# A change to a kernel

A Trainium2 kernel in raw Bass. Each change is traced through the code before it is run; then its result is given, and at the end why.

## The inputs

From the reference program:

~~~python
kernel_name = 'mk_flamingo_gated_d4_seqx_r8_74ab02'
~~~

The reference program's inputs, by name, type and shape:

~~~text
x: float32 [32, 128, 128]
ctx_2048: float32 [32, 128, 256]
itok_Bx1_68_817: int32 [32, 1]
mask_BxS2_fk1: float32 [32, 128]
mask_BxS2_if0: int32 [32, 128]
g_xattn: float32 [4]
g_ffn: float32 [4]
L0_xattn_W_src: float32 [256, 256]
L0_xattn_b_src: float32 [256]
L0_xattn_W_tgt: float32 [128, 128]
L0_xattn_b_tgt: float32 [128]
L0_xattn_W_out: float32 [128, 256]
L0_xattn_b_out: float32 [128]
L0_ffn_W_gate: float32 [128, 8]
L0_ffn_b_gate: float32 [8]
L0_ffn_W1: float32 [8, 128, 128]
L0_ffn_b1: float32 [8, 128]
L0_ffn_W2: float32 [8, 128, 128]
L0_ffn_b2: float32 [8, 128]
L1_xattn_W_in: float32 [128, 128]
L1_xattn_b_in: float32 [128]
L1_xattn_g_res: float32 [128]
L1_xattn_g_init: float32 [256]
L1_ffn_router_w: float32 [128, 16]
L1_ffn_wg_r: float32 [16, 128, 32]
L1_ffn_wu_r: float32 [16, 128, 32]
L1_ffn_wd_r: float32 [16, 32, 128]
L1_ffn_wg_s: float32 [2, 128, 64]
L1_ffn_wu_s: float32 [2, 128, 64]
L1_ffn_wd_s: float32 [2, 64, 128]
L2_xattn_Wq: float32 [128, 1024]
L2_xattn_Wkv: float32 [256, 2048]
L2_xattn_null_kv: float32 [2, 64]
L2_xattn_Wout: float32 [1024, 128]
L2_xattn_ln_scale: float32 [128]
L2_xattn_ln_bias: float32 [128]
L2_ffn_attention_mask: float32 [4, 1, 512, 512]
L2_ffn_position_ids: int32 [4, 512]
L2_ffn_router_w: float32 [128, 1]
L2_ffn_router_b: float32 [1]
L2_ffn_wq: float32 [128, 128]
L2_ffn_wk: float32 [128, 128]
L2_ffn_wv: float32 [128, 128]
L2_ffn_wo: float32 [128, 128]
L2_ffn_w1: float32 [128, 512]
L2_ffn_w2: float32 [512, 128]
L2_ffn_ln1: float32 [128]
L2_ffn_ln2: float32 [128]
L3_xattn_b: float32 [128]
L3_ffn_W_exp: float32 [128, 512]
L3_ffn_b_exp: float32 [512]
L3_ffn_up_weights: float32 [9, 256, 2, 2]
L3_ffn_up_bias: float32 [512]
L3_ffn_down_weights: float32 [9, 256, 2, 2]
L3_ffn_W_con: float32 [512, 128]
L3_ffn_b_con: float32 [128]
L3_ffn_down_bias: float32 [128]
~~~

## The kernel

This version passes the check below. Parts that the changes do not touch are left out, as marked.

~~~python
from contextlib import ExitStack
import concourse.bass as bass
from concourse import mybir
F32 = mybir.dt.float32
BF16 = mybir.dt.bfloat16
I32 = mybir.dt.int32
U32 = mybir.dt.uint32
ALU = mybir.AluOpType
ACT = mybir.ActivationFunctionType
AX = mybir.AxisListType
P = 128
NB = 32
D = 128
DC = 256
G4 = 4
# ... lines 16 to 22 left out
SEL = 16
KEEP = 15
def done(n):
    return n + BASE
def bc(ap, shape):
    return ap.broadcast_to(shape)
def setup_block(nc, K, A):
    with ExitStack() as c:
        def sb(name, shape, dt=F32):
            return c.enter_context(nc.sbuf_tensor(name, shape, dt))
        def sem(name):
            return c.enter_context(nc.semaphore(name))
# ... lines 35 to 125 left out
def ln_statistics(nc, K, v, chain):
# ... lines 127 to 140 left out
class Attention:
    def __init__(self, nc, c, tag, groups, seqs, first, extra, psum_steps, shared=()):
        self.groups, self.seqs, self.tag = groups, seqs, tag
        self.units = seqs * groups
        self.turns = NB // seqs
        self.sched, self.copies_first = [], []
        for i in range(first, first + self.units):
            steps, others = [], []
            for kind, j in (("T", i), ("S", i + 2), ("V", i - 1)):
                unit = j % self.units
# ... lines 151 to 159 left out
        def sem(name):
            return c.enter_context(nc.semaphore(f"{tag}_{name}"))
        self.scores_ready = sem("scores_ready")
        self.max_ready = sem("max_ready")
        self.shifted = sem("shifted")
        self.exp_ready = sem("exp_ready")
        self.turned = sem("turned")
        self.turned_copied = sem("turned_copied")
        self.summed = sem("summed")
        self.recip_ready = sem("recip_ready")
        self.null_ready = sem("null_ready")
        self.weighed = sem("weighed")
        self.normed = sem("normed")
        self.ln_chain = sem("ln_chain")
        self.rstd_ready = sem("rstd_ready")
        self.centred_ready = sem("centred_ready")
        self.xn_ready = sem("xn_ready")
        self.wait_carried = sem("wait_carried")
        self.x_done = sem("x_done")
        self.j_steps = [(ahead, s) for ahead, s in self.sched if s[0] in psum_steps]
        assert len(self.j_steps) % 2 == 0
        self.j_ready = {s: sem(f"ready_{s}") for s in psum_steps}
        self.copied = {s: sem(f"copied_{s}") for s in psum_steps}
        self.shared = shared
    def run(self, engine, step_of, copies_first=False):
        sched = self.copies_first if copies_first else self.sched
        for ahead, step in sched:
# ... lines 187 to 191 left out
        for ahead, step in sched:
            if not ahead:
                step_of(self.turns - 1, step)
    def unit(self, it, k, g):
        return self.units * it + self.groups * k + g
    def j_index(self, kind, k):
        return [s for _, s in self.j_steps].index((kind, k))
    def j_bank(self, kind, k):
        return self.j_index(kind, k) % 2
# ... lines 201 to 214 left out
        return done((2 if kind in self.shared else 1) * n)
def start_counts(engine, sems):
    for s in sems:
        engine.sem_inc(s, BASE)
class Buffers:
    pass
def attn_buffers(nc, c, tag):
    def sb(name, shape, dt=F32):
        return c.enter_context(nc.sbuf_tensor(f"{tag}_{name}", shape, dt))
    B = Buffers()
    B.shift = sb("shift", [P, 2, 4])
    B.exp = sb("exp", [P, 2, 4, P])
    B.expT = sb("expT", [P, 2, 4, P])
    B.max = sb("max", [P, 2, 4])
    B.rec = sb("rec", [P, 2, 4])
    B.null = sb("null", [P, 4, 4])
    B.sum = sb("sum", [P, 2, 4])
    return B
def pe_turn(nc, K, pe, a, B, it, k, g, ready):
    u = a.unit(it, k, g)
    s = (a.groups * k + g) % 2
    pe.wait_ge(ready, done(u + 1))
    pe.wait_ge(a.turned_copied, done(u - 1))
    for h in range(4):
        m = nc.tensor.transpose(K.T[:, s, h * P:(h + 1) * P], B.exp[:, s, h, :], K.w["ident"][:, :])
    m.then_inc(a.turned, 1)
def pe_values(nc, K, pe, a, B, it, k, g, values, width):
    u = a.unit(it, k, g)
    s = (a.groups * k + g) % 2
    pe.wait_ge(a.turned_copied, done(u + 1))
    pe.wait_ge(a.normed, done(u - 1))
    for h in range(4):
        m = nc.tensor.matmul(K.O[:, s, h * width:(h + 1) * width], B.expT[:, s, h, :], values(h),
                             start=True, stop=True)
    m.then_inc(a.summed, 1)
def dve_shift(nc, K, v, a, B, it, k, g, scale, clamp=False):
    u = a.unit(it, k, g)
    s = (a.groups * k + g) % 2
    scores = K.S[:, s, :].rearrange("p (h k) -> p h k", h=4)
    v.wait_ge(a.scores_ready, done(u + 1))
    v.wait_ge(a.exp_ready, done(u - 1))
    nc.vector.tensor_reduce(B.max[:, s, :], scores, AX.X, ALU.max).then_inc(a.max_ready, 1)
    v.wait_ge(a.max_ready, done(u + 1))
    if clamp:
        nc.vector.tensor_scalar(B.shift[:, s, :], B.max[:, s, :], 0.0, -scale, ALU.max, ALU.mult).then_inc(a.shifted, 1)
    else:
        nc.vector.tensor_scalar(B.shift[:, s, :], B.max[:, s, :], -scale, None, ALU.mult).then_inc(a.shifted, 1)
def act_exp(nc, K, act, a, B, it, k, g, scale, null=False):
    u = a.unit(it, k, g)
    s = (a.groups * k + g) % 2
    act.wait_ge(a.shifted, done(u + 1))
    if null:
        act.wait_ge(a.weighed, done(u - 3))
        nc.scalar.activation(B.null[:, g, :], B.shift[:, s, :], ACT.Exp).then_inc(a.null_ready, 1)
    act.wait_ge(a.turned, done(u - 1))
    for h in range(4):
        sums = {"accum_out": B.sum[:, s, h:h + 1]} if null else {}
        m = nc.scalar.activation(B.exp[:, s, h, :], K.S[:, s, h * P:(h + 1) * P], ACT.Exp, bias=B.shift[:, s, h:h + 1],
                                 scale=scale, **sums)
    m.then_inc(a.exp_ready, 1)
def act_copy_turned(nc, K, act, a, B, it, k, g):
    u = a.unit(it, k, g)
    s = (a.groups * k + g) % 2
    act.wait_ge(a.turned, done(u + 1))
    act.wait_ge(a.summed, done(u - 1))
    nc.scalar.copy(B.expT[:, s, :, :], K.T[:, s, :].rearrange("p (h k) -> p h k", h=4)).then_inc(a.turned_copied, 1)
def dve_norm(nc, K, v, a, B, it, k, g, out, width):
    u = a.unit(it, k, g)
    s = (a.groups * k + g) % 2
    o = K.O[:, s, 0:4 * width].rearrange("p (h w) -> p h w", h=4)
    v.wait_ge(a.summed, done(u + 1))
    nc.vector.reciprocal(B.rec[:, s, :].unsqueeze(2), o[:, :, width - 1:width]).then_inc(a.recip_ready, 1)
    v.wait_ge(a.recip_ready, done(u + 1))
    nc.vector.tensor_tensor(out, o[:, :, 0:width - 1], bc(B.rec[:, s, :].unsqueeze(2), [P, 4, width - 1]),
                            ALU.mult).then_inc(a.normed, 1)
def pool_rstd(nc, K, pool, ln_chain, rstd_ready):
    pool.wait_ge(ln_chain, 7)
    for own in (slice(0, G4), slice(G4, NB)):
        nc.gpsimd.tensor_tensor(K.rstd[:, own], K.var[:, own], K.neg_half[:, own], ALU.pow).then_inc(rstd_ready, 1)
def pool_normalise(nc, K, pool, a, xn, turn, k):
    b = a.seqs * turn + k
    own = bass.ds(b, 1)
    if k == 0:
        seqs = bass.ds(b, a.seqs)
        nc.gpsimd.tensor_tensor(K.rstd[:, seqs], K.var[:, seqs], K.neg_half[:, 0:a.seqs], ALU.pow).then_inc(a.rstd_ready, 1)
    pool.wait_ge(a.copied["x"], done(b - 1))
    pool.sem_inc(a.wait_carried, 1)
    nc.gpsimd.tensor_tensor(xn[:, k % 2, :], K.x[:, b, :], bc(K.mean[:, own], [P, D]), ALU.subtract).then_inc(a.centred_ready, 1)
    if k == 0:
        pool.wait_ge(a.rstd_ready, done(turn + 1))
    pool.wait_ge(a.centred_ready, done(b + 1))
    pool.sem_inc(a.wait_carried, 1)
# ... lines 307 to 492 stand in the diff
        turn(2 * pair + 1, 1, False)
    turn(TURNS4 - 2, 0, False)
    turn(TURNS4 - 1, 1, True)
def normalise4(nc, K, v, it, xn, xn_ready, used):
    v.wait_ge(used, done(it))
    for j in range(G4):
        b = 4 * it + j
        n = nc.vector.tensor_scalar(xn[:, j, :], K.x[:, b, :], K.mean[:, bass.ds(b, 1)], K.rstd[:, bass.ds(b, 1)],
                                    ALU.subtract, ALU.mult)
    n.then_inc(xn_ready, 1)
TOP2_STEPS = 5
def top2_buffers(sb, experts):
    return {"value": sb("top_value", [P, G4, 8]), "index": sb("top_index", [P, G4, 8], U32), "place": sb("top_place", [P, G4, 2]),
            "equal": sb("top_equal", [P, G4, 2, experts]), "chosen": sb("top_chosen", [P, G4, experts])}
def top2(nc, K, v, top, score, experts, at, step, carried):
    v.sem_inc(carried, 1)
    for j in range(G4):
        m = nc.vector.max(top["value"][:, j, :], score[:, j, :])
    m.then_inc(step, 1)
    v.wait_ge(step, at(1))
    v.sem_inc(carried, 1)
    for j in range(G4):
        m = nc.vector.max_index(top["index"][:, j, :], top["value"][:, j, :], score[:, j, :])
    m.then_inc(step, 1)
    v.wait_ge(step, at(2))
    nc.vector.tensor_copy(top["place"][:, :, :], top["index"][:, :, 0:2]).then_inc(step, 1)
    v.wait_ge(step, at(3))
    shape = [P, 2, experts]
    for j in range(G4):
        m = nc.vector.tensor_tensor(top["equal"][:, j, :, :], bc(K.w["iota_row"][:, 0:experts].unsqueeze(1), shape),
                                    bc(top["place"][:, j, :].unsqueeze(2), shape), ALU.is_equal)
    m.then_inc(step, 1)
    v.wait_ge(step, at(4))
    nc.vector.tensor_tensor(top["chosen"][:, :, :], top["equal"][:, :, 0, :], top["equal"][:, :, 1, :], ALU.add).then_inc(step, 1)
    v.wait_ge(step, at(5))
def layer0_ffn(nc, K, A):
    E = EXPERTS0
    with ExitStack() as c:
        def sb(name, shape, dt=F32):
            return c.enter_context(nc.sbuf_tensor(f"f0_{name}", shape, dt))
        def sem(name):
            return c.enter_context(nc.semaphore(f"f0_{name}"))
        xn = sb("xn", [P, G4, D])
        xnT = sb("xnT", [P, 2, G4 * P])
        score = sb("score", [P, G4, E])
        top = top2_buffers(sb, E)
# ... lines 539 to 544 left out
        ln_chain = sem("ln_chain")
        rstd_ready = sem("rstd_ready")
        xn_ready = sem("xn_ready")
# ... lines 548 to 555 left out
        bias_ready = sem("bias_ready")
# ... lines 557 to 563 left out
        with nc.Block() as block:
# ... lines 565 to 569 left out
            def _(pool):
                pool_rstd(nc, K, pool, ln_chain, rstd_ready)
                pool.wait_ge(up_loaded, 16)
                pool.wait_ge(K.w_loaded[7], K.w_count[7])
# ... lines 574 to 582 left out
                        m = nc.tensor.transpose(K.T[:, 0, j * P:(j + 1) * P], xn[:, j, :], K.w["ident"][:, :])
# ... lines 584 to 597 left out
                        m = nc.tensor.transpose(K.J[0:E, 1, j * P:(j + 1) * P], weight[:, s, j, :], K.w["ident"][:, :])
# ... lines 599 to 706 left out
                            nc.vector.tensor_tensor(K.hot[:, :, :], bc(K.w["ident"][:, :].unsqueeze(1), [P, NB, P]),
                                                    bc(K.plug[:, :].unsqueeze(2), [P, NB, P]), ALU.mult)
# ... lines 709 to 718 left out
def butterfly(nc, pool, rows, spare, w, fold, transposed):
    R = rows.shape[1]
    n = 0
    for r in range(R):
        src, dst = rows[:, r, :], spare[:, r, :]
        for stage in (reversed(range(9)) if transposed else range(9)):
# ... lines 725 to 738 left out
            src, dst = dst, src
# ... lines 740 to 743 left out
def layer1_attention(nc, K, A):
# ... lines 745 to 748 left out
    with ExitStack() as c:
        def sb(name, shape, dt=F32):
            return c.enter_context(nc.sbuf_tensor(f"l1_{name}", shape, dt))
        def sem(name):
            return c.enter_context(nc.semaphore(f"l1_{name}"))
# ... lines 754 to 766 left out
        ln_chain = sem("ln_chain")
# ... lines 768 to 774 left out
        turned = sem("turned")
        hT_ready = sem("hT_ready")
        sum_ready = sem("sum_ready")
        x_done = sem("x_done")
        with nc.Block() as block:
# ... lines 780 to 837 left out
            def _(pool):
                start_counts(pool, [scales_ready])
                pool.wait_ge(pre, 9)
                with pool.Fori(0, TURNS4) as it:
                    own = bass.ds(G4 * it, G4)
# ... lines 843 to 855 left out
                def turn(it, s, last):
                    if not last:
                        prepare(it + 1, 1 - s)
# ... lines 859 to 873 left out
                        m = nc.tensor.transpose(K.T[:, s, j * P:(j + 1) * P], hn[:, j, :], K.w["ident"][:, :])
# ... lines 875 to 892 left out
def layer1_ffn(nc, K, A):
    E = EXPERTS1
    CH = 5
    with ExitStack() as c:
        def sb(name, shape, dt=F32):
            return c.enter_context(nc.sbuf_tensor(f"f1_{name}", shape, dt))
        def sem(name):
            return c.enter_context(nc.semaphore(f"f1_{name}"))
        xn = sb("xn", [P, G4, D])
        xnT = sb("xnT", [P, 2, G4 * P])
# ... lines 903 to 905 left out
        top = top2_buffers(sb, E)
# ... lines 907 to 914 left out
        ln_chain = sem("ln_chain")
        rstd_ready = sem("rstd_ready")
        xn_ready = sem("xn_ready")
# ... lines 918 to 922 left out
        exp_ready = sem("exp_ready")
# ... lines 924 to 932 left out
        x_done = sem("x_done")
# ... lines 934 to 937 left out
        with nc.Block() as block:
# ... lines 939 to 956 left out
                        m = nc.tensor.transpose(K.J[:, 0, j * P:(j + 1) * P], xn[:, j, :], K.w["ident"][:, :])
# ... lines 958 to 967 left out
                        m = nc.tensor.transpose(K.J[0:E, 0, j * P:(j + 1) * P], comb[:, j, :], K.w["ident"][:, :])
# ... lines 969 to 1007 left out
            def _(act):
# ... lines 1009 to 1018 left out
                def exp(it):
# ... lines 1020 to 1042 left out
            def _(v):
# ... lines 1044 to 1063 left out
                def step(it, n, ins):
# ... lines 1065 to 1115 left out
def layer2_attention(nc, K, A):
    H, HD, NT = 16, 64, 8
    UNITS = 2 * NB
    HALF = NT // 2
    scale = float(HD) ** -0.5
    with ExitStack() as c:
        def sb(name, shape, dt=F32):
            return c.enter_context(nc.sbuf_tensor(f"l2_{name}", shape, dt))
        def sem(name):
            return c.enter_context(nc.semaphore(f"l2_{name}"))
        ctxT = sb("ctxT", [P, 4, 2, P])
        xn = sb("xn", [P, 2, D])
        xnT = sb("xnT", [P, 2, P])
        qT = sb("qT", [P, 2, NT, P])
        kT = sb("kT", [P, 2, NT, P])
        vals = sb("vals", [P, 2, NT, P])
        exp = sb("exp", [P, 2, NT, P + 1])
        expT = sb("expT", [P, NT, P])
        attnT = sb("attnT", [P, 2, NT, P])
        top = sb("top", [P, 2, NT])
        rec = sb("rec", [P, 2, NT])
        xb = sb("xb", [P, 2, D])
# ... lines 1138 to 1145 left out
        ctx_loaded = [sem(f"ctx_loaded{k}") for k in range(4)]
        prepared = sem("prepared")
        ln_chain = sem("ln_chain")
        rstd_ready = sem("rstd_ready")
        xn_ready = sem("xn_ready")
        x_turned = sem("x_turned")
        xT_copied = sem("xT_copied")
        k_ready = sem("k_ready")
        k_copied = sem("k_copied")
        q_ready = sem("q_ready")
        q_copied = sem("q_copied")
        v_ready = sem("v_ready")
        v_copied = sem("v_copied")
        scores_ready = sem("scores_ready")
        max_ready = sem("max_ready")
        clamped = sem("clamped")
        shifted = sem("shifted")
        exp_ready = sem("exp_ready")
        sum_ready = sem("sum_ready")
        recip_ready = sem("recip_ready")
        weighed = sem("weighed")
        turned = sem("turned")
        turned_copied = sem("turned_copied")
        summed = sem("summed")
        attn_copied = sem("attn_copied")
        o_ready = sem("o_ready")
# ... lines 1172 to 1174 left out
        xb_ready = sem("xb_ready")
        x_done = sem("x_done")
# ... lines 1177 to 1212 left out
                def turn_x(b):
                    pe.wait_ge(xn_ready, b + 1)
                    pe.wait_ge(k_copied, 2 * b + 2)
                    nc.tensor.transpose(K.J[:, 1, 0:P], xn[:, b % 2, :], ident[:, :]).then_inc(x_turned, 1)
# ... lines 1217 to 1236 left out
                def turn(b, i):
                    u = 2 * b + i
                    pe.wait_ge(weighed, u + 1)
                    need(pe, turned_copied, u)
                    for n in range(NT):
                        m = nc.tensor.transpose(K.T[:, n // HALF, (n % HALF) * P:(n % HALF + 1) * P], exp[:, u % 2, n, 0:P], ident[:, :])
                    m.then_inc(turned, 1)
# ... lines 1244 to 1374 left out
                def copy_keys(b, i):
                    act.wait_ge(k_ready, 2 * b + i + 1)
                    nc.scalar.activation(kT[:, b % 2, HALF * i:HALF * i + HALF, :], tiles(K.J[:, i, :]), ACT.Identity,
                                         bias=neg_nullk[:, 0:1]).then_inc(k_copied, 1)
                def copy_x(b):
                    act.wait_ge(x_turned, b + 1)
                    nc.scalar.copy(xnT[:, b % 2, :], K.J[:, 1, 0:P]).then_inc(xT_copied, 1)
                def copy_query(b, i):
                    act.wait_ge(q_ready, 2 * b + i + 1)
                    nc.scalar.copy(qT[:, b % 2, HALF * i:HALF * i + HALF, :], tiles(K.J[:, 1, :])).then_inc(q_copied, 1)
                def exponent(b, i):
                    u = 2 * b + i
                    act.wait_ge(shifted, u + 1)
                    nc.scalar.activation(exp[:, u % 2, :, :], exp[:, u % 2, :, :], ACT.Exp, scale=scale).then_inc(exp_ready, 1)
                def copy_turned(b, i):
                    act.wait_ge(turned, 2 * b + i + 1)
                    nc.scalar.copy(expT[:, :, :], K.T[:, :, :].rearrange("p a (h k) -> p (a h) k", k=P)).then_inc(turned_copied, 1)
# ... lines 1392 to 1425 left out
                def rstd(own):
                    nc.gpsimd.tensor_tensor(K.rstd[:, own], K.var[:, own], K.neg_half[:, own], ALU.pow).then_inc(rstd_ready, 1)
                def normalise(b):
                    pool.wait_ge(rstd_ready, 1 if b < G4 else 2)
                    need(pool, x_turned, b - 1)
                    nc.gpsimd.tensor_scalar(xn[:, b % 2, :], K.x[:, b, :], K.mean[:, b:b + 1], K.rstd[:, b:b + 1],
                                            ALU.subtract, ALU.mult).then_inc(xn_ready, 1)
# ... lines 1433 to 1443 left out
                def residual(b):
                    need(pool, x_done, b - 1)
                    nc.gpsimd.tensor_tensor(xb[:, b % 2, :], K.x[:, b, :], gbias[:, :], ALU.add).then_inc(xb_ready, 1)
# ... lines 1447 to 1464 left out
def layer2_ffn(nc, K, A):
    NG, GB = 4, 8
    H, HD = 16, 8
    W = HD + 1
# ... lines 1469 to 1474 left out
    with ExitStack() as c:
        def sb(name, shape, dt=F32):
            return c.enter_context(nc.sbuf_tensor(f"f2_{name}", shape, dt))
        def sem(name):
            return c.enter_context(nc.semaphore(f"f2_{name}"))
        xn = sb("xn", [P, NB, D])
        big = sb("big", [P, NB, P])
        big2 = sb("big2", [P, NB, P])
        kz = big2[:, :, :].rearrange("p (s h) t -> p s h t", s=2)
# ... lines 1484 to 1487 left out
        top = sb("top", [NB, SEL])
# ... lines 1489 to 1496 left out
        turns = sb("turns", [P, 4, 4])
# ... lines 1498 to 1512 left out
        qT = sb("qT", [P, NG, P])
        kT = sb("kT", [P, NG, P])
        vx = sb("vx", [P, NG, H, W])
# ... lines 1516 to 1521 left out
        ln_chain = sem("ln_chain")
# ... lines 1523 to 1537 left out
        x_done = sem("x_done")
# ... lines 1539 to 1548 left out
        B = attn_buffers(nc, c, "f2a")
# ... lines 1550 to 1570 left out
                nc.tensor.transpose(K.S[0:NB, 0, 0:P], wr[:, :], K.w["ident"][:, :]).then_inc(event["router_turned"], 1)
# ... lines 1572 to 1588 left out
                    nc.tensor.transpose(K.T[:, 0, g * P:(g + 1) * P], xsT[:, g, :], K.w["ident"][:, :])
                for g in range(NG):
                    m = nc.tensor.transpose(K.T[:, 1, g * RC:(g + 1) * RC], tabT[0:RC, g, :], K.w["ident"][0:RC, 0:RC])
# ... lines 1592 to 1604 left out
                    m = nc.tensor.transpose(K.J[:, 0, g * P:(g + 1) * P], rope[:, g, 0:H, :], K.w["ident"][:, :])
                m.then_inc(event["q_turned"], 1)
                for g in range(NG):
                    m = nc.tensor.transpose(K.T[:, 0, g * P:(g + 1) * P], rope[:, g, H:2 * H, :], K.w["ident"][:, :])
# ... lines 1609 to 1625 left out
                    m = nc.tensor.transpose(K.J[:, 0, g * P:(g + 1) * P], attn[:, g, :], K.w["ident"][:, :])
# ... lines 1627 to 1635 left out
                        m = nc.tensor.transpose(K.T[:, t % 2, j * P:(j + 1) * P], big[:, G4 * t + j, :], K.w["ident"][:, :])
# ... lines 1637 to 1639 left out
                    m = nc.tensor.transpose(K.J[:, 0, g * P:(g + 1) * P], sq[:, g, :], K.w["ident"][:, :])
# ... lines 1641 to 1700 left out
                nc.gpsimd.tensor_tensor(K.rstd[:, :], K.var[:, :], K.neg_half[:, :], ALU.pow).then_inc(event["rstd"], 1)
# ... lines 1702 to 1848 left out
def need(engine, sem, n):
    if n > 0:
        engine.wait_ge(sem, n)
def layer3_attention(nc, K, A):
    H, HD = 16, 8
    UNITS = 2 * NB
    C = 32
    with ExitStack() as c:
        def sb(name, shape, dt=F32):
            return c.enter_context(nc.sbuf_tensor(f"l3_{name}", shape, dt))
        def sem(name):
            return c.enter_context(nc.semaphore(f"l3_{name}"))
        kT = sb("kT", [P, 4, P])
        kz = sb("kz", [P, 2, 4, P])
        head4 = sb("head4", [P, 4])
        vx = sb("vx", [P, 2, H, C])
        xn = sb("xn", [P, 2, D])
        qT = sb("qT", [P, 2, P])
        top = sb("top", [P, 2, 8])
        exp = sb("exp", [P, 2, 8, P])
        expT = sb("expT", [P, 2, 8, P])
        sums = sb("sums", [P, 4, P])
        rec = sb("rec", [P, 2, H])
        upd = sb("upd", [P, 2, D])
        ln_chain = sem("ln_chain")
        rstd_ready = sem("rstd_ready")
        keys_loaded = [sem(f"keys_loaded{k}") for k in range(4)]
        constants_set = sem("constants_set")
        keys_ready = sem("keys_ready")
        values_ready = sem("values_ready")
        xn_ready = sem("xn_ready")
        xn_turned = sem("xn_turned")
        query_ready = sem("query_ready")
        scores_ready = sem("scores_ready")
        max_ready = sem("max_ready")
        shifted = sem("shifted")
        exp_ready = sem("exp_ready")
# ... lines 1886 to 1907 left out
                def turn_x(b):
                    pe.wait_ge(xn_ready, b + 1)
                    need(pe, normed, b - 3)
                    nc.tensor.transpose(K.O[:, 1, 0:P], xn[:, b % 2, :], ident[:, :]).then_inc(xn_turned, 1)
# ... lines 1912 to 1926 left out
                def turn(u):
                    pe.wait_ge(exp_ready, u + 1)
                    need(pe, turned_copied, u)
                    for i in range(8):
                        m = nc.tensor.transpose(K.T[:, i // 4, (i % 4) * P:(i % 4 + 1) * P], exp[:, u % 2, i, :], ident[:, :])
                    m.then_inc(turned, 1)
# ... lines 1933 to 1992 left out
                def statistics(b):
                    v.wait_ge(x_done, b + 1)
                    nc.vector.bn_stats(K.st6[:, b, :], K.x[:, b, :])
# ... lines 1996 to 2009 left out
                def copy_query(b):
                    act.wait_ge(xn_turned, b + 1)
                    need(act, scores_ready, 2 * (b - 1))
                    nc.scalar.mul(qT[:, b % 2, :], K.O[:, 1, 0:P], float(HD) ** -0.5).then_inc(query_ready, 1)
                def exponent(u):
                    act.wait_ge(shifted, u + 1)
                    nc.scalar.activation(exp[:, u % 2, :, :], exp[:, u % 2, :, :], ACT.Exp).then_inc(exp_ready, 1)
                def copy_turned(u):
                    act.wait_ge(turned, u + 1)
                    need(act, summed, u - 1)
                    nc.scalar.copy(expT[:, u % 2, :, :], K.T[:, :, :].rearrange("p a (h k) -> p (a h) k", k=P)).then_inc(turned_copied, 1)
# ... lines 2021 to 2039 left out
                def normalise(b):
                    pool.wait_ge(rstd_ready, 1 if b < G4 else 2)
                    need(pool, xn_turned, b - 1)
                    nc.gpsimd.tensor_scalar(xn[:, b % 2, :], K.x[:, b, :], K.mean[:, b:b + 1], K.rstd[:, b:b + 1],
                                            ALU.subtract, ALU.mult).then_inc(xn_ready, 1)
                def keys(b):
                    pool.wait_ge(keys_loaded[b % 4], 16 * (b // 4) + 16)
                    need(pool, scores_ready, 2 * (b - 1))
                    nc.gpsimd.tensor_tensor(kz[:, b % 2, :, :], bc(kT[:, b % 4, :].unsqueeze(1), [P, 4, P]),
                                            bc(head4[:, :].unsqueeze(2), [P, 4, P]), ALU.mult).then_inc(keys_ready, 1)
# ... lines 2050 to 2074 left out
        def sb(name, shape, dt=F32):
            return c.enter_context(nc.sbuf_tensor(f"f3_{name}", shape, dt))
        def sem(name):
            return c.enter_context(nc.semaphore(f"f3_{name}"))
# ... lines 2079 to 2253 left out
def program(nc, A, out):
    with ExitStack() as c:
        def sb(name, shape, dt=F32):
            return c.enter_context(nc.sbuf_tensor(name, shape, dt))
        def ps(name):
            return c.enter_context(nc.psum_tensor(name, [P, 2, 512], F32))
        def sem(name):
            return c.enter_context(nc.semaphore(name))
# ... lines 2262 to 2279 left out
        weights.update({name: early.enter_context(nc.sbuf_tensor("w_" + name, shapes[name], F32)) for name in shapes
# ... lines 2281 to 2389 left out
~~~

## The check

Each version is built for the chip and then run in the instruction-level simulator with its race detector on. The run must end, and the outputs must be finite and agree with the reference within bounds. A version can fail by a data race, a semaphore race, a deadlock, NaN or inf, wrong values, a read of memory that it has not written, or a refusal by the build. The simulator fills memory that was never written with NaN and refuses most reads of bytes that still belong to an earlier tile. The race detector takes semaphore waits and drains, with what follows from them, as order. Queue order serves between TensorE's matmuls and transposes, except in the row-tile case below; on another engine it does not order a compute instruction's write after an earlier compute instruction's read, whatever the distance. It also counts as data races, when nothing orders them, two engines on one PSUM bank and 32-partition quadrant, reads included; two matmuls from different row tiles of one tiling mode into one bank and quadrant; and two Pool instructions in which different Q7 cores both read or both write the same 16 partitions, the cores being counted from each operand's start partition. A wait on an engine's compute instruction covers its earlier compute instructions. Most reads of SBUF or PSUM bytes last written under another tensor's name are refused, padding included.

## Change 1, to the kernel above

~~~diff
--- before.py
+++ after.py
@@ -307,186 +307,299 @@
     nc.gpsimd.tensor_tensor(xn[:, k % 2, :], xn[:, k % 2, :], bc(K.rstd[:, own], [P, D]), ALU.mult).then_inc(a.xn_ready, 1)
 def layer0_attention(nc, K, A):
     H, HD = 8, 16
-    W = HD + 1
+    HALF = H // 2
+    C = 32
+    scale = float(HD) ** -0.5
     with ExitStack() as c:
         def sb(name, shape, dt=F32):
             return c.enter_context(nc.sbuf_tensor(f"l0_{name}", shape, dt))
         def sem(name):
             return c.enter_context(nc.semaphore(f"l0_{name}"))
-        extra = (("u", 3), ("v", -1), ("k", -5), ("q", -3), ("o", 4), ("x", -4))
-        a = Attention(nc, c, "l0", 2, 4, 3, extra, ("k", "v", "x", "q", "u", "o"))
-        B = attn_buffers(nc, c, "l0")
         ctxT = sb("ctxT", [P, 4, 2, P])
         mask_bc = sb("mask_bc", [P, NB, P])
-        mask_col = sb("mask_col", [P, NB])
+        neg_rows = sb("neg_rows", [P, NB * P], BF16)
+        head4 = sb("head4", [P, HALF])
+        w_pad = sb("w_pad", [P, 2, D])
+        b_v = sb("b_v", [P, 1])
+        b_v_all = sb("b_v_all", [P, P])
+        gate_bias = sb("gate_bias", [P, D])
         xn = sb("xn", [P, 2, D])
         xnT = sb("xnT", [P, 4, P])
         qT = sb("qT", [P, 2, P])
         kT = sb("kT", [P, 2, P])
-        kz = sb("kz", [P, 2, H, P])
-        vx = sb("vx", [P, 2, H, W])
-        upd = sb("upd", [P, 2, D])
-        updT = sb("updT", [P, 2, D])
+        kz = sb("kz", [P, 2, HALF, P])
+        vx = sb("vx", [P, 3, H, C])
+        top = sb("top", [P, 2, H])
+        exp = sb("exp", [P, 2, H, P])
+        expT = sb("expT", [P, H, P])
+        rec = sb("rec", [P, 2 * P])
+        updT = sb("updT", [P, 2, 2, P])
+        xb = sb("xb", [P, 2, D])
         ctx_loaded = [sem(f"ctx_loaded{k}") for k in range(4)]
-        neg_row = sb("neg_row", [1, NB * P], BF16)
-        mask_loaded = sem("mask_loaded")
+        mask_loaded = [sem(f"mask_loaded{i}") for i in range(4)]
+        cleared = sem("cleared")
         neg_moved = sem("neg_moved")
+        w_pad_loaded = sem("w_pad_loaded")
+        b_v_loaded = sem("b_v_loaded")
+        constants_set = sem("constants_set")
+        bias_summed = sem("bias_summed")
+        bias_ready = sem("bias_ready")
+        ln_chain = sem("ln_chain")
+        rstd_ready = sem("rstd_ready")
+        xn_ready = sem("xn_ready")
+        x_turned = sem("x_turned")
+        xT_copied = sem("xT_copied")
+        k_ready = sem("k_ready")
+        k_copied = sem("k_copied")
         keys_ready = sem("keys_ready")
-        ones_set = sem("ones_set")
+        v_ready = sem("v_ready")
+        v_copied = sem("v_copied")
+        q_ready = sem("q_ready")
+        q_copied = sem("q_copied")
+        scores_ready = sem("scores_ready")
+        max_ready = sem("max_ready")
+        shifted = sem("shifted")
+        exp_ready = sem("exp_ready")
+        turned = sem("turned")
+        turned_copied = sem("turned_copied")
+        summed = sem("summed")
+        recip_ready = sem("recip_ready")
+        upd_ready = sem("upd_ready")
+        o_ready = sem("o_ready")
+        xb_ready = sem("xb_ready")
+        x_done = sem("x_done")
         with nc.Block() as block:
             @block.sync
             def _(sp):
+                context = A["ctxT"].rearrange("b (c p) t -> p b c t", p=P)
+                def load_context(b):
+                    need(sp, v_ready, b - 3)
+                    sp.dma_start(ctxT[:, b % 4, :, :], context[:, b, :, :]).then_inc(ctx_loaded[b % 4], 16)
+                sp.dma_start(b_v[:, :], A["b_srcv"].rearrange("o p -> p o")).then_inc(b_v_loaded, 16)
+                load_context(0)
                 mv = A["mask_BxS2_fk1"].rearrange("(o b) k -> o b k", o=1)
-                sp.dma_start(mask_bc[:, :, :], bc(mv, [P, NB, P])).then_inc(mask_loaded, 16)
-                sp.dma_start(mask_col[:, :], A["maskT"]).then_inc(mask_loaded, 16)
-                sp.dma_start(neg_row[0:1, :].rearrange("o (b k) -> o b k", b=NB), K.neg32[:, :]).then_inc(neg_moved, 16)
-                context = A["ctxT"].rearrange("b (c p) t -> p b c t", p=P)
+                for i in range(4):
+                    own = slice(8 * i, 8 * i + 8)
+                    sp.dma_start(mask_bc[:, own, :], bc(mv[:, own, :], [P, 8, P])).then_inc(mask_loaded[i], 16)
+                sp.wait_ge(cleared, 2)
+                for e in range(2):
+                    sp.dma_start(neg_rows[64 * e:64 * e + 1, :].rearrange("o (b k) -> o b k", b=NB), K.neg32[:, :]).then_inc(neg_moved, 16)
+                for h in range(H):
+                    g, j = divmod(h, 4)
+                    sp.dma_start(w_pad[C * j:C * j + HD, g, :], A["w_out0T"][D + HD * h:D + HD * h + HD, :]).then_inc(w_pad_loaded, 16)
                 for turn in range(TURNS4):
                     for b in range(4 * turn, 4 * turn + 4):
-                        sp.wait_ge(a.copied["v"], done(b - 3))
-                        sp.dma_start(ctxT[:, b % 4, :, :], context[:, b, :, :]).then_inc(ctx_loaded[b % 4], 16)
+                        if b > 0:
+                            load_context(b)
                     if turn + 1 < len(WEIGHTS):
                         K.load_weights(sp, turn + 1)
                     own = slice(G4 * turn, G4 * turn + G4)
                     sp.dma_start(K.ctx[:, own, :], A["ctx_2048"].rearrange("b p f -> p b f")[:, own, :]).then_inc(K.ctx_loaded, 16)
             @block.tensor
             def _(pe):
-                start_counts(pe, [a.scores_ready, a.turned, a.summed, *a.j_ready.values()])
+                ident = K.w["ident"]
                 pe.wait_ge(K.w_loaded[0], K.w_count[0])
-                pe.wait_ge(neg_moved, 16)
-                def step_of(it, step):
-                    kind, k = step[0], step[1]
-                    b = 4 * it + k
-                    if kind in a.copied:
-                        a.wait_bank(pe, it, kind, k)
-                        J = K.J[:, a.j_bank(kind, k), 0:P]
-                    if kind == "k":
-                        pe.wait_ge(ctx_loaded[k], 16 * it + 16)
-                        for j in range(2):
-                            m = nc.tensor.matmul(J, K.w["w_src"][:, j, 0:D], ctxT[:, k, j, :], start=(j == 0), stop=(j == 1))
-                    elif kind == "v":
-                        for j in range(2):
-                            nc.tensor.matmul(J, ctxT[:, k, j, :], K.w["w_src"][:, j, D:2 * D], start=(j == 0), stop=False)
-                        m = nc.tensor.matmul(J, K.ones_row[0:1, :], K.w["b_srcv"][0:1, :], start=False, stop=True)
-                    elif kind == "x":
-                        pe.wait_ge(a.xn_ready, done(b + 1))
-                        m = nc.tensor.transpose(J, xn[:, k % 2, :], K.w["ident"][:, :])
-                    elif kind == "q":
-                        pe.wait_ge(a.copied["x"], done(4 * it + k + 1))
-                        m = nc.tensor.matmul(J, K.w["w_tgt"][:, :], xnT[:, k, :], start=True, stop=True)
-                    elif kind == "u":
-                        pe.wait_ge(a.normed, done(a.unit(it, k, 1) + 1))
-                        m = nc.tensor.transpose(J, upd[:, k % 2, :], K.w["ident"][:, :])
-                    elif kind == "o":
-                        pe.wait_ge(a.copied["u"], done(4 * it + k + 1))
-                        nc.tensor.matmul(J, xnT[:, k, :], K.w["w_out0"][:, 0, :], start=True, stop=False)
-                        nc.tensor.matmul(J, K.ones_row[0:1, :], K.w["b_out0"][0:1, :], start=False, stop=False)
-                        m = nc.tensor.matmul(J, updT[:, k % 2, :], K.w["w_out0"][:, 1, :], start=False, stop=True)
-                    elif kind == "S":
-                        g = step[2]
-                        u = a.unit(it, k, g)
-                        s = (2 * k + g) % 2
-                        if g == 0:
-                            pe.wait_ge(a.copied["q"], done(4 * it + k + 1))
-                            pe.wait_ge(keys_ready, done(4 * it + k + 1))
-                        pe.wait_ge(a.exp_ready, done(u - 1))
-                        neg = bc(neg_row[0:1, bass.ds((4 * it + k) * P, P)].unsqueeze(1), [1, 4, P])
-                        nc.tensor.matmul(K.S[:, s, :], qT[:, k % 2, :], kz[:, k % 2, 4 * g:4 * g + 4, :],
-                                         start=True, stop=False)
-                        nc.tensor.matmul(K.S[:, s, :], K.ones_bf[0:1, :], neg, start=False, stop=True)\
-                            .then_inc(a.scores_ready, 1)
-                    elif kind == "T":
-                        pe_turn(nc, K, pe, a, B, it, k, step[2], a.exp_ready)
-                    elif kind == "V":
-                        g = step[2]
-                        if g == 0:
-                            pe.wait_ge(a.copied["v"], done(4 * it + k + 1))
-                        pe_values(nc, K, pe, a, B, it, k, g, lambda h: vx[:, k % 2, 4 * g + h, :], W)
-                    if kind in a.copied:
-                        m.then_inc(a.j_ready[kind], 1)
-                a.run(pe, step_of)
+                def turn_x(b):
+                    pe.wait_ge(xn_ready, b + 1)
+                    need(pe, x_done, b - 3)
+                    nc.tensor.transpose(K.J[:, 0, 0:P], xn[:, b % 2, :], ident[:, :]).then_inc(x_turned, 1)
+                def keys(b):
+                    pe.wait_ge(ctx_loaded[b % 4], 16 * (b // 4) + 16)
+                    need(pe, q_copied, b)
+                    for j in range(2):
+                        m = nc.tensor.matmul(K.J[:, 1, 0:P], K.w["w_src"][:, j, 0:D], ctxT[:, b % 4, j, :], start=(j == 0), stop=(j == 1))
+                    m.then_inc(k_ready, 1)
+                def values(b):
+                    pe.wait_ge(xT_copied, b + 1)
+                    for j in range(2):
+                        m = nc.tensor.matmul(K.J[:, 0, 0:P], ctxT[:, b % 4, j, :], K.w["w_src"][:, j, D:2 * D], start=(j == 0), stop=(j == 1))
+                    m.then_inc(v_ready, 1)
+                def query(b):
+                    pe.wait_ge(xT_copied, b + 1)
+                    pe.wait_ge(k_copied, b + 1)
+                    nc.tensor.matmul(K.J[:, 1, 0:P], K.w["w_tgt"][:, :], xnT[:, b % 4, :], start=True, stop=True).then_inc(q_ready, 1)
+                def score(b):
+                    pe.wait_ge(q_copied, b + 1)
+                    pe.wait_ge(keys_ready, b + 1)
+                    need(pe, shifted, b)
+                    for e in range(2):
+                        own = slice(64 * e, 64 * e + 64)
+                        nc.tensor.matmul(K.S[:, e, :], qT[own, b % 2, :], kz[own, b % 2, :, :], start=True, stop=False)
+                    for e in range(2):
+                        own = slice(64 * e, 64 * e + 64)
+                        neg = bc(neg_rows[own, b * P:(b + 1) * P].unsqueeze(1), [64, HALF, P])
+                        m = nc.tensor.matmul(K.S[:, e, :], K.ones_bf[own, :], neg, start=False, stop=True)
+                    m.then_inc(scores_ready, 1)
+                def turn(b):
+                    pe.wait_ge(exp_ready, b + 1)
+                    need(pe, turned_copied, b)
+                    for h in range(H):
+                        m = nc.tensor.transpose(K.T[:, h // 4, (h % 4) * P:(h % 4 + 1) * P], exp[:, b % 2, h, :], ident[:, :])
+                    m.then_inc(turned, 1)
+                def attend(b):
+                    pe.wait_ge(turned_copied, b + 1)
+                    pe.wait_ge(v_copied, b + 1)
+                    need(pe, upd_ready, b - 1)
+                    for h in range(H):
+                        g, j = divmod(h, 4)
+                        nc.tensor.matmul(K.O[C * j:C * j + C, b % 2, g * P:(g + 1) * P], vx[:, b % 3, h, :], expT[:, h, :],
+                                         start=True, stop=True)
+                    for h in range(H):
+                        g, j = divmod(h, 4)
+                        m = nc.tensor.matmul(K.O[C * j:C * j + C, b % 2, 2 * P + g * P:2 * P + (g + 1) * P], K.ones_f[:, 0:C],
+                                             expT[:, h, :], start=True, stop=True)
+                    m.then_inc(summed, 1)
+                def project(b):
+                    pe.wait_ge(upd_ready, b + 1)
+                    pe.wait_ge(v_copied, min(b + 4, NB))
+                    need(pe, x_done, b)
+                    nc.tensor.matmul(K.J[:, 0, 0:P], xnT[:, b % 4, :], K.w["w_out0"][:, 0, :], start=True, stop=False)
+                    for g in range(2):
+                        m = nc.tensor.matmul(K.J[:, 0, 0:P], updT[:, b % 2, g, :], w_pad[:, g, :], start=False, stop=(g == 1))
+                    m.then_inc(o_ready, 1)
+                pe.wait_ge(constants_set, 3)
+                nc.tensor.matmul(K.O[:, 0, 0:P], b_v_all[:, :], K.w["w_out0"][:, 1, :], start=True, stop=False)
+                nc.tensor.matmul(K.O[:, 0, 0:P], K.ones_row[0:1, :], K.w["b_out0"][0:1, :], start=False, stop=True).then_inc(bias_summed, 1)
+                turn_x(0)
+                keys(0)
+                values(0)
+                query(0)
+                pe.wait_ge(neg_moved, 32)
+                pe.wait_ge(bias_ready, 1)
+                for b in range(NB + 2):
+                    if b < NB:
+                        score(b)
+                    if b + 1 < NB:
+                        turn_x(b + 1)
+                        keys(b + 1)
+                        values(b + 1)
+                    if 0 < b <= NB:
+                        turn(b - 1)
+                    if b + 1 < NB:
+                        query(b + 1)
+                    if b == 2:
+                        pe.wait_ge(w_pad_loaded, 16 * H)
+                    if b > 1:
+                        project(b - 2)
+                    if 0 < b <= NB:
+                        attend(b - 1)
             @block.vector
             def _(v):
-                start_counts(v, [a.max_ready, a.shifted, a.recip_ready, a.normed, a.x_done,
-                                 a.copied["k"], a.copied["q"], a.copied["o"]])
-                nc.vector.memset(vx[:, :, :, HD:W], 1.0).then_inc(ones_set, 1)
-                ln_statistics(nc, K, v, a.ln_chain)
+                nc.vector.memset(neg_rows[:, :], 0.0).then_inc(cleared, 1)
+                nc.vector.memset(w_pad[:, :, :], 0.0).then_inc(cleared, 1)
+                ln_statistics(nc, K, v, ln_chain)
+                nc.vector.memset(vx[:, :, :, HD:C], 0.0).then_inc(constants_set, 1)
                 v.wait_ge(K.w_loaded[0], K.w_count[0])
-                v.wait_ge(mask_loaded, 32)
+                nc.vector.tensor_reduce(head4[:, :], K.w["head16"][:, :].rearrange("p (e l) -> p l e", e=2), AX.X, ALU.add)\
+                    .then_inc(constants_set, 1)
+                v.wait_ge(b_v_loaded, 16)
+                nc.vector.tensor_scalar(b_v_all[:, :], K.ones_f[:, :], b_v[:, 0:1], None, ALU.mult).then_inc(constants_set, 1)
                 v.wait_ge(K.gates_ready, 1)
-                def step_of(it, step):
-                    kind, k = step[0], step[1]
-                    b = 4 * it + k
-                    if kind in ("k", "q"):
-                        v.wait_ge(a.j_ready[kind], done(b + 1))
-                        if kind == "k":
-                            v.wait_ge(keys_ready, done(b - 1))
-                        else:
-                            v.wait_ge(a.scores_ready, done(a.unit(it, k, 1) + 1 - 4))
-                        dst, bias = (kT, K.w["b_srck"]) if kind == "k" else (qT, K.w["b_tgt"])
-                        nc.vector.scalar_tensor_tensor(
-                            out=dst[:, k % 2, :], in0=K.J[:, a.j_bank(kind, k), 0:P], scalar=bias[:, 0:1],
-                            in1=mask_bc[:, b, :], op0=ALU.add, op1=ALU.mult).then_inc(a.copied[kind], 1)
-                    elif kind == "S":
-                        dve_shift(nc, K, v, a, B, it, k, step[2], float(HD) ** -0.5)
-                    elif kind == "V":
-                        g = step[2]
-                        if g == 0:
-                            v.wait_ge(a.copied["u"], done(b - 1))
-                        dve_norm(nc, K, v, a, B, it, k, g,
-                                 upd[:, k % 2, 64 * g:64 * g + 64].rearrange("p (h d) -> p h d", h=4), W)
-                    elif kind == "o":
-                        v.wait_ge(a.j_ready[kind], done(b + 1))
-                        nc.vector.scalar_tensor_tensor(
-                            out=K.x[:, b, :], in0=K.J[:, a.j_bank(kind, k), 0:P], scalar=K.tg[:, 0:1],
-                            in1=K.x[:, b, :], op0=ALU.mult, op1=ALU.add).then_inc(a.copied["o"], 1)
-                        v.wait_ge(a.copied["o"], done(b + 1))
-                        nc.vector.bn_stats(K.st6[:, b, :], K.x[:, b, :])
-                a.run(v, step_of)
+                v.wait_ge(bias_summed, 1)
+                nc.vector.tensor_scalar(gate_bias[:, :], K.O[:, 0, 0:P], K.tg[:, 0:1], None, ALU.mult).then_inc(bias_ready, 1)
+                grid = K.S[:, :, :].rearrange("p a (h k) -> p (a h) k", k=P)
+                def copy_query(b):
+                    if b % 8 == 0:
+                        v.wait_ge(mask_loaded[b // 8], 16)
+                    v.wait_ge(q_ready, b + 1)
+                    nc.vector.scalar_tensor_tensor(out=qT[:, b % 2, :], in0=K.J[:, 1, 0:P], scalar=K.w["b_tgt"][:, 0:1],
+                                                   in1=mask_bc[:, b, :], op0=ALU.add, op1=ALU.mult).then_inc(q_copied, 1)
+                def shift(b):
+                    s = b % 2
+                    v.wait_ge(scores_ready, b + 1)
+                    nc.vector.tensor_reduce(top[:, s, :], grid, AX.X, ALU.max).then_inc(max_ready, 1)
+                    v.wait_ge(max_ready, b + 1)
+                    nc.vector.tensor_tensor(exp[:, s, :, :], grid, bc(top[:, s, :].unsqueeze(2), [P, H, P]), ALU.subtract)\
+                        .then_inc(shifted, 1)
+                def divide(b):
+                    v.wait_ge(summed, b + 1)
+                    nc.vector.reciprocal(rec[:, :], K.O[:, b % 2, 2 * P:4 * P]).then_inc(recip_ready, 1)
+                    v.wait_ge(recip_ready, b + 1)
+                    nc.vector.tensor_tensor(updT[:, b % 2, :, :].rearrange("p g t -> p (g t)"), K.O[:, b % 2, 0:2 * P], rec[:, :], ALU.mult)\
+                        .then_inc(upd_ready, 1)
+                def finish(b):
+                    v.wait_ge(o_ready, b + 1)
+                    v.wait_ge(xb_ready, b + 1)
+                    nc.vector.scalar_tensor_tensor(out=K.x[:, b, :], in0=K.J[:, 0, 0:P], scalar=K.tg[:, 0:1], in1=xb[:, b % 2, :],
+                                                   op0=ALU.mult, op1=ALU.add).then_inc(x_done, 1)
+                def statistics(b):
+                    v.wait_ge(x_done, b + 1)
+                    nc.vector.bn_stats(K.st6[:, b, :], K.x[:, b, :])
+                copy_query(0)
+                for b in range(NB + 2):
+                    if b < NB:
+                        shift(b)
+                    if b + 1 < NB:
+                        copy_query(b + 1)
+                    if b > 1:
+                        finish(b - 2)
+                    if 0 < b <= NB:
+                        divide(b - 1)
+                    if b > 1:
+                        statistics(b - 2)
             @block.scalar
             def _(act):
-                start_counts(act, [a.exp_ready, a.turned_copied, a.copied["x"], a.copied["v"], a.copied["u"]])
-                act.wait_ge(mask_loaded, 32)
-                act.wait_ge(ones_set, 1)
-                def step_of(it, step):
-                    kind, k = step[0], step[1]
-                    b = 4 * it + k
-                    if kind in ("x", "u"):
-                        act.wait_ge(a.j_ready[kind], done(b + 1))
-                        act.wait_ge(a.copied["o"], done(b - 3 if kind == "x" else b - 1))
-                        nc.scalar.copy(xnT[:, k, :] if kind == "x" else updT[:, k % 2, :], K.J[:, a.j_bank(kind, k), 0:P])\
-                            .then_inc(a.copied[kind], 1)
-                    elif kind == "v":
-                        act.wait_ge(a.j_ready[kind], done(b + 1))
-                        act.wait_ge(a.summed, done(a.unit(it, k, 1) + 1 - 4))
-                        nc.scalar.mul(vx[:, k % 2, :, 0:HD], K.J[:, a.j_bank(kind, k), 0:P].rearrange("p (h d) -> p h d", h=H),
-                                      mask_col[:, bass.ds(b, 1)]).then_inc(a.copied["v"], 1)
-                    elif kind == "S":
-                        act_exp(nc, K, act, a, B, it, k, step[2], float(HD) ** -0.5)
-                    elif kind == "T":
-                        act_copy_turned(nc, K, act, a, B, it, k, step[2])
-                a.run(act, step_of, copies_first=True)
+                act.wait_ge(constants_set, 1)
+                def copy_x(b):
+                    act.wait_ge(x_turned, b + 1)
+                    nc.scalar.copy(xnT[:, b % 4, :], K.J[:, 0, 0:P]).then_inc(xT_copied, 1)
+                def copy_keys(b):
+                    act.wait_ge(k_ready, b + 1)
+                    need(act, keys_ready, b - 1)
+                    nc.scalar.activation(kT[:, b % 2, :], K.J[:, 1, 0:P], ACT.Identity, bias=K.w["b_srck"][:, 0:1]).then_inc(k_copied, 1)
+                def copy_values(b):
+                    act.wait_ge(v_ready, b + 1)
+                    nc.scalar.copy(vx[:, b % 3, :, 0:HD], K.J[:, 0, 0:P].rearrange("p (h d) -> p h d", h=H)).then_inc(v_copied, 1)
+                def exponent(b):
+                    act.wait_ge(shifted, b + 1)
+                    nc.scalar.activation(exp[:, b % 2, :, :], exp[:, b % 2, :, :], ACT.Exp, scale=scale).then_inc(exp_ready, 1)
+                def copy_turned(b):
+                    act.wait_ge(turned, b + 1)
+                    nc.scalar.copy(expT[:, :, :], K.T[:, :, :].rearrange("p a (h k) -> p (a h) k", k=P)).then_inc(turned_copied, 1)
+                for b in range(NB + 1):
+                    if b == 0:
+                        copy_x(0)
+                        copy_keys(0)
+                        copy_values(0)
+                    else:
+                        exponent(b - 1)
+                    if b + 1 < NB:
+                        copy_x(b + 1)
+                        copy_keys(b + 1)
+                        copy_values(b + 1)
+                    if b > 0:
+                        copy_turned(b - 1)
             @block.gpsimd
             def _(pool):
-                start_counts(pool, [keys_ready, a.rstd_ready, a.centred_ready, a.xn_ready])
-                pool.wait_ge(a.ln_chain, 7)
-                pool.wait_ge(K.w_loaded[0], K.w_count[0])
-                pool_normalise(nc, K, pool, a, xn, 0, 0)
-                def keys_and_rows(it, k):
-                    b = 4 * it + k
-                    pool.wait_ge(a.copied["k"], done(b + 1))
-                    pool.wait_ge(a.scores_ready, done(2 * b - 2))
-                    nc.gpsimd.tensor_tensor(kz[:, k % 2, :, :], bc(kT[:, k % 2, :].unsqueeze(1), [P, H, P]),
-                                            bc(K.w["head16"][:, :].unsqueeze(2), [P, H, P]), ALU.mult).then_inc(keys_ready, 1)
-                    if k < 3:
-                        pool_normalise(nc, K, pool, a, xn, it, k + 1)
-                    elif not isinstance(it, int):
-                        pool_normalise(nc, K, pool, a, xn, it + 1, 0)
-                with pool.Fori(0, a.turns - 1) as it:
-                    for k in range(4):
-                        keys_and_rows(it, k)
-                for k in range(4):
-                    keys_and_rows(a.turns - 1, k)
+                pool.wait_ge(ln_chain, 7)
+                def rstd(own):
+                    nc.gpsimd.tensor_tensor(K.rstd[:, own], K.var[:, own], K.neg_half[:, own], ALU.pow).then_inc(rstd_ready, 1)
+                def normalise(b):
+                    pool.wait_ge(rstd_ready, 1 if b < G4 else 2)
+                    need(pool, x_turned, b - 1)
+                    nc.gpsimd.tensor_scalar(xn[:, b % 2, :], K.x[:, b, :], K.mean[:, b:b + 1], K.rstd[:, b:b + 1],
+                                            ALU.subtract, ALU.mult).then_inc(xn_ready, 1)
+                def mask_keys(b):
+                    pool.wait_ge(k_copied, b + 1)
+                    need(pool, scores_ready, b - 1)
+                    nc.gpsimd.tensor_tensor(kz[:, b % 2, :, :], bc(kT[:, b % 2, :].unsqueeze(1), [P, HALF, P]),
+                                            bc(head4[:, :].unsqueeze(2), [P, HALF, P]), ALU.mult).then_inc(keys_ready, 1)
+                def residual(b):
+                    need(pool, x_done, b - 1)
+                    nc.gpsimd.tensor_tensor(xb[:, b % 2, :], K.x[:, b, :], gate_bias[:, :], ALU.add).then_inc(xb_ready, 1)
+                rstd(slice(0, G4))
+                normalise(0)
+                normalise(1)
+                pool.wait_ge(constants_set, 2)
+                mask_keys(0)
+                rstd(slice(G4, NB))
+                pool.wait_ge(bias_ready, 1)
+                for b in range(NB):
+                    if b + 1 < NB:
+                        if b > 0:
+                            normalise(b + 1)
+                        mask_keys(b + 1)
+                    residual(b)
 def run_turns(engine, turn):
     with engine.Fori(0, TURNS4 // 2 - 1) as pair:
         turn(2 * pair, 0, False)
~~~

### Trace

1. Hunks in order.
- Buffers: `neg_rows` (zeroed, rows 0 and 64 filled), `head4`, `w_pad`, `b_v`, `b_v_all`, `gate_bias`; `kz` in two slots of `HALF` heads, `vx` in three slots of eight 32-wide heads, single `expT` and `rec`, double `exp`, `top`, `updT`, `xb`; new semaphores counted from 0.
- sync: context ring of 4, mask in four DMAs, two `neg_rows` DMAs, eight `w_pad` DMAs.
- PE: J bank 0 for x, values and projection; J bank 1 for keys and query; S by 64-row tiles; T; O by 32-column tiles.
- vector, scalar, gpsimd: rewritten for a static loop over 32 batches.

2. Score layout. `head4` sums `head16` over e, so row p has a one at l = (p//16)%4. Rows 0..63 times `kz` slot l give head l in S bank 0; rows 64..127 give head 4+l in bank 1. Each S bank takes writes from only one 64-row tile, both for the product and the `neg` matmul, so two row tiles never meet in a bank. `start=True` clears one bank only, and the other group is in the other bank. Zeros outside rows 0 and 64 make the 64-row `neg` product add the row once. `K.ones_bf` and `K.ones_f` are allocated in left-out lines; their full height cannot be confirmed here.

3. Softmax algebra. `shift` stores S-max, `exponent` applies exp(scale·). This equals the old exp(scale·S-scale·max). Keys and values are no longer masked; masked keys still receive `neg`, so their weight vanishes as long as a row has an unmasked key. The mask data are left out. Value bias: weights sum to 1, so b_v passes whole to the output. `b_v_all` column-constant gives sum_p b_v[p]·w_out0[p,n], plus `b_out0`, times `K.tg`. `finish` forms tg·J + x + gate_bias: same value as before.

4. Output layout. Head h = 4g+j lands at O rows 32j..32j+31, columns g·128; sums go to 256+g·128, at most column 511. All four quadrants and all 512 columns are written before `divide`. Each is a one-matmul group; per the Trainium skill's PSUM page `first_mm` clears bits and not data, so the later starts leave the weighted values. Rows 16..31 come from the `vx` memset zeros, and `w_pad` rows there are zero. `w_pad[C*j:C*j+HD, g]` takes `w_out0T` rows 128+16h: correct heads. Is any of `vx` unwritten? `constants_set` 1 covers the pads and `copy_values` the rest.

5. Startup. v: memsets raise `cleared` to 2, statistics, then `constants_set` 1, 2, 3, all on one engine in order. Sync waits `cleared` 2, then 32 on `neg_moved` and 128 on `w_pad_loaded`; both waits are for the full total. PE waits `constants_set` 3, writes O bank 0, then turn_x(0), keys(0), values(0), query(0). Scalar has no wait on `w_loaded[0]` for `b_srck`; it waits `k_ready`, which follows PE's wait on the load. `attend(0)` reuses O bank 0 only after `bias_ready` 1.

6. J bank 0. At trip b=5: turn_x(6) needs `x_done` 3; the last projection issued is project(2), read by finish(2), which makes 3. values(6) waits `xT_copied` 7. project(3) waits `v_copied` 7 and `x_done` 3. All three readers are closed. Tail: project(29), (30), (31) wait `v_copied` 32 by the `min`, and `x_done` 29, 30, 31. First trips: turn_x(1), (2), (3) need no projection wait, since project(0) comes later in trip 2. Bank 1: keys(6) needs `q_copied` 6, query(6) needs `k_copied` 7.

7. Is S, T or O hit by two engines? score(b) needs `shifted` b, after both reads of the previous grid. turn(b) needs `turned_copied` b. attend(b) needs `upd_ready` b-1, the second read of the same O slot by divide(b-2). Other slots are other banks. Closed.

8. Single `expT`: copy_turned(b) waits `turned` b+1; turn(b) in trip b+1 comes after attend(b-1) in trip b on PE, so the wait covers the old reads. `exp` slot: shift(b+2) waits score(b+2), issued after turn(b). `vx` slot (b+1)%3: last read attend(b-2) in trip b-1, before values(b+1). `xnT` slot (b+1)%4: last read project(b-3) in trip b-1, before turn_x(b+1). `qT`: copy_query(b+1) waits query(b+1), after score(b). `updT`: summed b+1 follows project(b-2).

9. Single `rec`: reciprocal(b) overwrites what multiply(b-1) reads, on one engine, where queue order does not count. `attend(b)` itself waits only `upd_ready` b-1, one short. Does anything supply b? In trip b+1 project(b-1) runs before attend(b) and waits `upd_ready` (b-1)+1 = b. So `summed` b+1 implies multiply(b-1) done; for b=1 this is project(0) in trip 2. `top`: two slots, with `scores_ready` b+1 following `shifted` b.

10. Pool and DMA slots. mask_keys(b) needs `scores_ready` b-1, so score(b-2) is through. copy_keys(b) needs `keys_ready` b-1. normalise(b) needs `x_turned` b-1. residual(b) needs `x_done` b-1, so finish(b-2) has read `xb`; it reads K.x[b] before finish(b) through `xb_ready`. Context b needs `v_ready` b-3, values(b-4) and its keys done. Per-slot semaphores reach 16·(b//4)+16 with one load in flight each. The mask semaphores are used once each. Rewriting `K.st6` follows `x_done`, which descends from `ln_chain` 7 through pool.

11. Deadlock, trip b. score(b) needs trip b-1 work of v and pool. exponent(b-1) needs `shifted` b from trip b-1, then copy_x, copy_keys, copy_values of b+1 need only PE's early steps. copy_keys(b+1) needs `keys_ready` b, mask_keys(b-1). turn(b-1) needs exponent(b-1), query(b+1) copy_keys(b+1), project(b-2) divide(b-2) of trip b-1, attend(b-1) copy_turned(b-1). v's copy_query, finish, divide follow PE's query, project, attend in the same order. residual(b) waits finish(b-2), whose `xb_ready` b-1 came two trips before, and normalise(b+1) and mask_keys(b+1) are issued ahead of it. No cycle; at b=31..33 the guards drop matching work on every engine, and scalar ends at 32 with copy_turned(31).

12. Legality. Each vector instruction has at most one PSUM tensor: multiply takes O and SBUF `rec`, subtract takes S and `top`. Pool operands are all SBUF. Output partitions start at 0, 32, 64, 96; row tiles at 0, 64. Old layer buffers come to about 53 KiB and the new ones to about 59 KiB per partition; the total with K is left out.

13. Forecast. No fault follows from the printed lines. The riskiest access is the reciprocal into single `rec`, closed by `pe.wait_ge(upd_ready, b + 1)` in `project`, ahead of `attend`. What remains is the unseen height of the ones tensors, the mask data and the SBUF total. A pass is expected.

Verdict before the run: it passes the check (chance of passing: 82 in 100).

### Result

The version failed with a data race.

~~~text
PsumBankConflict: PSUM bank conflict (core 0): PE WRITE(J) and the earlier Activation READ(J) both use PSUM bank 6, partitions 0-31, and nothing orders them: the earlier instruction is Activation instruction #13 and engine PE is only synchronized with Activation instructions through #12.
Prior Instruction I-2613 : ACT TensorCopy wait:S[l0_v_ready]>=1 out=[dt.float32@l0_vx_set:[[768, 128], [32, 8], [1, 16]]] in=[dt.float32@J_set:[[1024, 128], [1, 128]]]  update:S[l0_v_copied]++1
Current Instruction I-366 :  PE Matmult wait:S[l0_xn_ready]>=2 out=[dt.float32@J_set:[[1024, 128], [1, 128]]] in=[dt.float32@w_ident_set:[[128, 128], [1, 128]], dt.float32@l0_xn_set+128:[[256, 128], [1, 128]]] start_tensor_calc=True stop_tensor_calc=True is_transpose=True tile_size=(128, 128) tile_position=(0, 0)  update:S[l0_x_turned]++1
~~~

## Trying a fix

The PE write in the message waits for `l0_xn_ready` 2, so it is `turn_x(1)`. The Activation read waits for `l0_v_ready` 1, so it is `copy_values(0)`. Both use `K.J[:, 0, 0:P]`, reported as bank 6. Before `turn_x(1)`, PE waits for Activation only through `query(0)`'s `k_copied` 1; `copy_values(0)` follows `copy_keys(0)`. The rewritten `turn_x` waits only for `xn_ready` and, from b=4, `x_done`. From b=4 the preceding `project(b - 4)` supplies `v_copied` b, but `turn_x(1)`, `turn_x(2)` and `turn_x(3)` precede `project(0)`. Step 6 overlooked `copy_values` there. All three need `v_copied` b, so the wait belongs in `turn_x`. J bank 1 already alternates through `k_copied` and `q_copied`.

~~~diff
--- before.py
+++ after.py
@@ -403,4 +403,5 @@
                     pe.wait_ge(xn_ready, b + 1)
                     need(pe, x_done, b - 3)
+                    need(pe, v_copied, b)
                     nc.tensor.transpose(K.J[:, 0, 0:P], xn[:, b % 2, :], ident[:, :]).then_inc(x_turned, 1)
                 def keys(b):
~~~

`v_copied` b means `copy_values(b - 1)` has read J bank 0, which closes the first three trips; later trips already had that order. The wait cannot close a cycle: scalar issues that copy after at most `exponent(b - 3)`, whose `shifted` b-2 needs only earlier scores. No buffer grows and no count changes. The contents of the ones tensors and the mask data, unseen, could still hide a second fault, but a pass is likely. Chance of passing: 85 in 100.

The patched version passed the check.

The run confirms that waiting for `v_copied` b before `turn_x(b)` cures the fault; the patched version was not run on a chip. False are "only through `query(0)`'s `k_copied` 1" (`xT_copied` 1 too), "All three need `v_copied` b" (`attend(0)`'s `turned_copied` 1 covers `turn_x(3)`) and "needs only earlier scores" (`divide(b - 5)` precedes too).

## Why change 1 failed

The deciding rule, from the check, is that two engines on one bank and quadrant need an order, reads included. The Trainium skill's PSUM page says such an overlap raises `PSUM_COLLISION` and that colliding reads mostly return wrong data, so the kernel is at risk on a chip too, whenever the two meet. Before the change, `a.wait_bank(pe, it, kind, k)` stood ahead of the J writes; its left-out body likely gave this order.

The trace in hindsight. Step 6 went wrong. It took trip b=5 and found `project(3)` waiting for `v_copied` 7, then said "All three readers are closed". For the first trips it considered only the projection: "turn_x(1), (2), (3) need no projection wait, since project(0) comes later in trip 2". Before `turn_x(1)` and `turn_x(2)` PE has issued neither `project` nor `attend`, where the `v_copied` waits of the failing version stand.

In the middle trip its waits are right, but it names none for the copy of `values(5)` before `turn_x(6)`. The `v_copied` 7 it cites covers `values(6)` before `project(3)`, which is issued after `turn_x(6)`. The copy of `values(5)` is covered by `project(2)` in trip 4 with `v_copied` 6, and also by `attend(3)` there with `turned_copied` 4, since scalar runs `copy_turned(3)` after that copy.

Step 13 is therefore false where it says that no fault follows from the printed lines, and it named the wrong riskiest access. Step 5 also misplaces two waits, without bearing on the fault: sync issues the copies, and PE waits for `neg_moved` 32 and `w_pad_loaded` 128.

To carry over. When several producers share one PSUM bank in a software pipeline, list for each write the reader of the preceding write and the wait that covers it, and repeat this for the first trips, where guards drop the stages whose waits cover the steady state.
